# A change to a kernel

A Trainium2 kernel in Tile. Each change is traced through the code before it is run; then its result is given, and at the end why.

## The inputs

From the reference program:

~~~python
kernel_name = 'mk_gnn_resnorm_d2_gnn_r8_10e588'
~~~

The reference program's inputs, by name, type and shape:

~~~text
x: float32 [2500, 256]
src: int32 [82500]
dst: int32 [82500]
edge_type_8: int32 [82500]
edge_weight1: float32 [82500, 1]
L0_gnn_basis: float32 [2, 8, 256, 256]
L0_gnn_coeff: float32 [2, 8, 8]
L0_gnn_bias: float32 [2, 256]
L1_gnn_W_in: float32 [256, 256]
L1_gnn_b_in: float32 [256]
L1_gnn_W_agg: float32 [3, 256, 256]
L1_gnn_W_self: float32 [3, 256, 256]
L1_gnn_b_hid: float32 [3, 256]
L1_gnn_W_out: float32 [256, 256]
L1_gnn_b_out: float32 [256]
~~~

## The kernel

This version passes the check below. Lines that stand in the diff are not repeated here, as marked.

~~~python
import math
from contextlib import ExitStack
import numpy as np
import concourse.bass as bass
import concourse.tile as tile
from concourse import mybir
from concourse._compat import with_exitstack
F32 = mybir.dt.float32
F16 = mybir.dt.float16
I32 = mybir.dt.int32
AF = mybir.ActivationFunctionType
OP = mybir.AluOpType
AX = mybir.AxisListType
PSUM = bass.MemoryType.PSUM
DRAM = bass.MemoryType.DRAM
P = 128
N = 2500
E = 82500
D = 256
R = 8
B = 8
EPS = 1e-5
# ... lines 23 to 59 stand in the diff
    mv = pool.tile([P, nc.vector.BN_AGGR_DIM], F32, name="mv")
    nc.vector.bn_aggr(mv[:n], st[:n])
    sd = pool.tile([P, 1], F32, name="sd")
    nc.scalar.activation(sd[:n], mv[:n, 1:2], AF.Sqrt, bias=eps[:n])
    nc.vector.reciprocal(sd[:n], sd[:n])
    nc.vector.tensor_scalar(y[:n], y[:n], mv[:n, 0:1], sd[:n], op0=OP.subtract, op1=OP.mult)
def general(ctx, tc, x, srcT, dstT, etT, nrmT, wr_d, bias, w_in, b_in, w_agg, w_self, b_hid,
            w_out, b_out, out, x_d, h_d, x1_d):
    nc = tc.nc
    one = ctx.enter_context(tc.tile_pool(name="g_one", bufs=1))
    two = ctx.enter_context(tc.tile_pool(name="g_two", bufs=2))
    ps_s = ctx.enter_context(tc.tile_pool(name="g_ps_s", bufs=1, space=PSUM))
    ps_o = ctx.enter_context(tc.tile_pool(name="g_ps_o", bufs=1, space=PSUM))
    H = NT // 2
    iota = one.tile([P, H * P], F32, name="g_iota")
    nc.gpsimd.iota(iota, pattern=[[1, H * P]], base=0, channel_multiplier=0,
                   allow_small_or_imprecise_dtypes=True)
    iop = one.tile([P, 1], F32, name="g_iop")
    nc.gpsimd.iota(iop, pattern=[[0, 1]], base=0, channel_multiplier=1,
                   allow_small_or_imprecise_dtypes=True)
    ident = one.tile([P, P], F32, name="g_ident")
    nc.vector.tensor_scalar(ident, iota[:, :P], iop, None, op0=OP.is_equal)
    eps = one.tile([P, 1], F32, name="g_eps")
    nc.vector.memset(eps, EPS)
    zero = one.tile([P, 2 * D], F32, name="g_zero")
    nc.vector.memset(zero, 0.0)
    ones = one.tile([P, D], F32, name="g_ones")
    nc.vector.memset(ones, 1.0)
    src = one.tile([P, NCH], I32, name="g_src")
    nc.sync.dma_start(src, srcT)
    rel = one.tile([P, NCH], I32, name="g_rel")
    nc.sync.dma_start(rel, etT)
    dst_i = one.tile([P, NCH], I32, name="g_dsti")
    nc.sync.dma_start(dst_i, dstT)
    nrm = one.tile([P, NCH], F32, name="g_nrm")
    nc.sync.dma_start(nrm, nrmT)
    dst = one.tile([P, NCH], F32, name="g_dst")
    nc.vector.tensor_copy(dst, dst_i)
    dst_i = one.tile([P, NCH], I32, name="g_srcr")
    nc.vector.tensor_scalar(dst_i, src, float(R), None, op0=OP.mult)
    nc.vector.tensor_add(rel, dst_i, rel)
    W0 = one.tile([P, 2, 2, R, D], F32, name="g_W0")
    for l in range(2):
        for h in range(2):
            nc.sync.dma_start(W0[:, l, h], wr_d[l, :, h * P:(h + 1) * P].rearrange("r p o -> p r o"))
    mats = [w_in] + [w[l] for l in range(3) for w in (w_agg, w_self)] + [w_out]
    W1 = one.tile([P, len(mats), 2, D], F32, name="g_W1")
    for k, m in enumerate(mats):
        nc.sync.dma_start(W1[:, k], m.rearrange("(h p) o -> p h o", p=P))
    rows = [bias[0], bias[1], b_in, b_hid[0], b_hid[1], b_hid[2], b_out]
    bb = one.tile([P, len(rows), D], F32, name="g_bb")
    for k, m in enumerate(rows):
        nc.sync.dma_start(bb[:, k], bcast_rows(m, D))
    deg = one.tile([P, NT], F32, name="g_deg")
    def transposed(y, n):
        pt = ps_o.tile([P, 2, P], F32, name="g_pt")
        for f in range(2):
            nc.tensor.transpose(pt[:, f, :n], y[:n, f * P:(f + 1) * P], ident[:n, :n])
        yT = two.tile([P, 2, P], F32, name="g_yT")
        nc.vector.tensor_copy(yT[:, :, :n], pt[:, :, :n])
        return yT
    def segment_sum(table, ix, weights, finish):
        for half in range(2):
            acc = ps_s.tile([P, H // 2, 2 * D], F32, name="g_acc")
            for k in range(H // 2):
                nc.tensor.matmul(acc[:, k], zero[:, :P], zero, start=True, stop=False, skip_group_check=True)
            def chunk(c, n):
                m = two.tile([P, 3], F32, name="g_m")
                nc.vector.tensor_scalar(m[:n, 0:1], dst[:n, c], -float(half * H * P), None, op0=OP.add)
                if weights:
                    nc.vector.tensor_copy(m[:n, 1:2], nrm[:n, c])
                else:
                    nc.vector.memset(m[:n, 1:2], 1.0)
                v = ones
                if table is not None:
                    o = two.tile([P, 1], I32, name="g_o")
                    nc.vector.tensor_copy(o[:n], ix[:n, c])
                    v = two.tile([P, D], F32, name="g_v")
                    nc.gpsimd.indirect_dma_start(
                        out=v[:n], out_offset=None, in_=table,
                        in_offset=bass.IndirectOffsetOnAxis(ap=o[:n, 0:1], axis=0))
                S = two.tile([P, H, P], F32, name="g_S")
                nc.vector.tensor_scalar(S[:n].rearrange("p a b -> p (a b)"), iota[:n], m[:n, 0:1], m[:n, 1:2],
                                        op0=OP.is_equal, op1=OP.mult)
                for k in range(H):
                    nc.tensor.matmul(acc[:, k // 2, (k % 2) * D:(k % 2 + 1) * D], S[:n, k], v[:n],
                                     start=False, stop=False, skip_group_check=True)
            with tc.For_i(0, NCH - 1, 1) as i:
                chunk(bass.ds(i, 1), P)
            chunk(slice(NCH - 1, NCH), LAST)
            for k in range(H):
                finish(half * H + k, acc[:, k // 2, (k % 2) * D:(k % 2 + 1) * D])
    def project(h):
        for t in range(NT):
            n = rows_of(t)
            y = two.tile([P, D], F32, name="g_y")
            nc.sync.dma_start(y[:n], h[t * P:t * P + n])
            yT = transposed(y, n)
            xr = two.tile([P, R, D], F32, name="g_xr")
            for r in range(0, R, 2):
                po = ps_o.tile([P, 2, D], F32, name="g_po")
                for q in range(2):
                    for f in range(2):
                        nc.tensor.matmul(po[:n, q], yT[:, f, :n], W0[:, layer, f, r + q], start=(f == 0), stop=(f == 1))
                nc.scalar.copy(xr[:n, r:r + 2], po[:n])
            nc.sync.dma_start(x_d[t * P:t * P + n], xr[:n])
    def product(ins, n, b):
        po = ps_o.tile([P, D], F32, name="g_pm")
        for k, (yT, m) in enumerate(ins):
            for f in range(2):
                nc.tensor.matmul(po[:n], yT[:, f, :n], W1[:, m, f], start=(k + f == 0),
                                 stop=(k == len(ins) - 1 and f == 1))
        z = two.tile([P, D], F32, name="g_z")
        nc.vector.tensor_add(z[:n], po[:n], bb[:n, b])
        return z
    def end_rel(t, acc):
        n = rows_of(t)
        y = two.tile([P, D], F32, name="g_y")
        nc.vector.tensor_add(y[:n], acc[:n], bb[:n, layer])
        if layer == 0:
            nc.scalar.activation(y[:n], y[:n], AF.Relu)
            nc.sync.dma_start(h_d[0][t * P:t * P + n], y[:n])
            return
        xt = two.tile([P, D], F32, name="g_xt")
        nc.sync.dma_start(xt[:n], x[t * P:t * P + n])
        nc.vector.tensor_add(y[:n], y[:n], xt[:n])
        layernorm(nc, two, y, n, eps)
        nc.sync.dma_start(x1_d[t * P:t * P + n], y[:n])
        z = product([(transposed(y, n), 0)], n, 2)
        nc.sync.dma_start(h_d[1][t * P:t * P + n], z[:n])
    for layer in range(2):
        project(h_d[0] if layer else x)
        segment_sum(x_d.rearrange("n r o -> (n r) o"), rel, True, end_rel)
    def end_degree(t, acc):
        nc.vector.tensor_scalar(deg[:, t:t + 1], acc[:, 0:1], 1.0, None, op0=OP.max)
    segment_sum(None, None, False, end_degree)
    nc.vector.reciprocal(deg, deg)
    def end_mean(t, acc):
        n = rows_of(t)
        y = two.tile([P, D], F32, name="g_y")
        nc.vector.tensor_scalar(y[:n], acc[:n], deg[:n, t:t + 1], None, op0=OP.mult)
        aT = transposed(y, n)
        xt = two.tile([P, D], F32, name="g_xt")
        nc.sync.dma_start(xt[:n], h_d[(layer + 1) % 2][t * P:t * P + n])
        hT = transposed(xt, n)
        z = product([(aT, 1 + 2 * layer), (hT, 2 + 2 * layer)], n, 3 + layer)
        nc.scalar.activation(z[:n], z[:n], AF.Relu)
        if layer < 2:
            nc.sync.dma_start(h_d[layer % 2][t * P:t * P + n], z[:n])
            return
        q = product([(transposed(z, n), 7)], n, 6)
        xt = two.tile([P, D], F32, name="g_xt")
        nc.sync.dma_start(xt[:n], x1_d[t * P:t * P + n])
        nc.vector.tensor_add(q[:n], q[:n], xt[:n])
        layernorm(nc, two, q, n, eps)
        nc.sync.dma_start(out[t * P:t * P + n], q[:n])
# ... lines 216 to 259 stand in the diff
    import concourse.bacc as _bacc
    import concourse.tile as _tile
    from concourse import mybir as _mybir
    from concourse.bass_utils import run_bass_kernel_spmd as _run
    nc = _bacc.Bacc("TRN2", target_bir_lowering=False, num_devices=1)
    arrays, args = {}, []
    def give(name, a):
        a = np.ascontiguousarray(a)
        arrays[f"in_{name}_dram"] = a
        args.append(nc.dram_tensor(f"in_{name}_dram", a.shape, _mybir.dt.from_np(a.dtype), kind="ExternalInput").ap())
    def columns(name, fill):
        a = np.asarray(inputs[name]).reshape(E)
        if fill:
            a = np.concatenate([a, np.repeat(a[-1:], NCH * P - E)])
        else:
            a = np.pad(a, (0, NCH * P - E))
        return a.reshape(NCH, P)
    give("x", inputs["x"])
    dst = columns("dst", True)
    give("src", columns("src", False).T)
# ... lines 280 to 291 stand in the diff
    with _tile.TileContext(nc) as tc:
        gnn_kernel(tc, *args, o)
    r = _run(nc, [arrays], core_ids=[0])
    return r.results[0]["out_0_dram"]
~~~

## The check

Each version is built for the chip and then run in the instruction-level simulator with its race detector on. The run must end, and the outputs must be finite and agree with the reference within bounds. A version can fail by a data race, a semaphore race, a deadlock, NaN or inf, wrong values, a read of memory that it has not written, or a refusal by the build. The simulator fills memory that was never written with NaN and refuses most reads of bytes that still belong to an earlier tile. Tile gives a tile its slot at its first write; tiles of one tag take their slots in the order in which the code first writes them, while other ready work may be reordered; a deadlock over slots is found when the kernel is built.

## Change 1, to the kernel above

~~~diff
--- before.py
+++ after.py
@@ -23,37 +23,62 @@
 NCH = -(-E // P)
 LAST = E - (NCH - 1) * P
 NT = -(-N // P)
-WD = 7
-GC = 18
-NG = -(-NCH // GC)
-AB = 25
-NAB = N // AB
-SUB = 4
-MARGIN = 4.8
+TRI = [(0, 7), (2, 12), (5, 16)]
+QUI = [(0, 7), (2, 12), (5, 16), (9, 20), (12, 25)]
+TW, QW = 16, 25
+NTRI, NQUI = NCH // 3, NCH // 5
+assert NTRI * 3 == NCH and NQUI * 5 == NCH
+GT = 8
+NG = -(-NTRI // GT)
+NPAD = N + 28
 DB = 512
 NDB = -(-N // DB)
+SC = 32.0
+SW = 256.0
+MARGIN = 4.8
+GA = 15
+SA = 8
+GAP = 24
+LAGA = 26
+PARTS = [(0, 6), (6, 12), (12, 16)]
+BATCH = [(250, 17), (450, 15), (578, 6)]
 def rows_of(t):
     return min(P, N - t * P)
-def windows():
+def group_tiles():
     mean = E / N
+    def dev(e):
+        t = e / E
+        return MARGIN * math.sqrt((E - N) * t * (1 - t)) + 40
     lo, hi = [], []
-    for c in range(NCH):
-        e0, e1 = c * P, min(c * P + P, E) - 1
-        def dev(e):
-            t = e / E
-            return MARGIN * math.sqrt((E - N) * t * (1 - t)) + 40
-        lo.append(max(0, math.floor((e0 - dev(e0)) / mean) - 1))
-        hi.append(min(N, math.ceil((e1 + dev(e1)) / mean) + 2))
+    for g in range(NG):
+        e0, e1 = g * GT * 3 * P, min((g + 1) * GT * 3 * P, E) - 1
+        lo.append(max(0, math.floor((e0 - dev(e0)) / mean) - 1) // P)
+        hi.append((min(N, math.ceil((e1 + dev(e1)) / mean) + 2) - 1) // P)
     return lo, hi
-LO, HI = windows()
-WMAX = max(h - l for l, h in zip(LO, HI))
+TLO, THI = group_tiles()
+NB = len(TRI) + len(QUI) + 1
 def shape_constants():
-    crow = np.array([LO, [h - l for l, h in zip(LO, HI)]], np.float32)
+    g = np.arange(NCH) // (GT * 3)
+    crow = np.stack([np.array(TLO)[g] * P, np.array(THI)[g] * P])
     p = np.arange(P)
-    ccol = np.concatenate([(p % WD)[:, None], (p[:, None] % 16 == np.arange(16)[None, :])], 1)
-    return crow, ccol.astype(np.float32)
+    ccol = np.concatenate([(p % TW)[:, None], (p[:, None] % 16 == np.arange(16)[None, :])], 1)
+    cmax = np.array([b for _, b in TRI] + [b for _, b in QUI] + [P])
+    cmin = np.array([a for a, _ in TRI] + [a for a, _ in QUI] + [0])
+    return crow.astype(np.float32), ccol.astype(np.float32), np.concatenate([cmin, cmax]).astype(np.float32)
 def bcast_rows(ap, n):
     return bass.AP(tensor=ap.tensor, offset=ap.offset, ap=[[0, P], [1, n]])
+class Steps:
+    def __init__(self):
+        self.work = {}
+        self.now = -1
+    def at(self, step, fn, *args):
+        assert step > self.now
+        self.work.setdefault(step, []).append((fn, args))
+    def run_until(self, step):
+        while self.now < step:
+            self.now += 1
+            for fn, args in self.work.pop(self.now, ()):
+                fn(*args)
 def layernorm(nc, pool, y, n, eps):
     st = pool.tile([P, nc.vector.BN_STATS_DIM], F32, name="st")
     nc.vector.bn_stats(st[:n], y[:n])
@@ -216,44 +241,597 @@
     for layer in range(3):
         segment_sum(h_d[(layer + 1) % 2], src, False, end_mean)
 @with_exitstack
-def gnn_kernel(ctx, tc, x, srcT, dstT, etT, nrmT, dst0, dstk, crow, ccol,
+def gnn_kernel(ctx, tc, x, srcT, dstT, etT, nrmT, dst3, dst5, dst5q, dstk, crow, ccol, cbnd,
                basis, coeff, bias, w_in, b_in, w_agg, w_self, b_hid, w_out, b_out, out):
     nc = tc.nc
     ctx.enter_context(tc.manual_schedule())
     dram = ctx.enter_context(tc.tile_pool(name="dram", bufs=1, space=DRAM))
     wr_d = dram.tile([2, R, D, D], F32, name="wr_d")
-    h_d = [dram.tile([N, D], F32, name="h_d%d"%k) for k in range(2)]
+    h1_d = dram.tile([N, D], F32, name="h1_d")
     x1_d = dram.tile([N, D], F32, name="x1_d")
-    x_d = dram.tile([N, R, D], F32, name="x_d")
-    fl = ctx.enter_context(tc.tile_pool(name="fl", bufs=1))
-    flag = fl.tile([1, 1], I32, name="flag")
-    nc.vector.memset(flag, 1)
-    with tc.tile_pool(name="prep", bufs=1) as prep, tc.tile_pool(name="pp", bufs=2, space=PSUM) as pp:
-        ccs = prep.tile([P, 17], F32, name="ccs")
-        nc.sync.dma_start(ccs, ccol)
-        ps_t=pp
-        for l in range(2):
-            cf = prep.tile([P, R], F32, name="cf")
-            for b in range(B):
-                nc.sync.dma_start(cf[b * 16:(b + 1) * 16], bass.AP(
-                    tensor=coeff.tensor, offset=coeff.offset + l * R * B + b,
-                    ap=[[0, 16], [B, R]]))
-            mix = prep.tile([P, R, 16], F32, name="mix")
-            nc.vector.tensor_mul(mix, cf[:, :, None].to_broadcast([P, R, 16]),
-                                 ccs[:, None, 1:17].to_broadcast([P, R, 16]))
-            bs = prep.tile([P, 16, D], F32, name="bs")
-            nc.sync.dma_start(bs, basis[l].rearrange("b (i k) o -> (b i) k o", k=16))
-            wo = prep.tile([P, 16, D], F32, name="wo")
-            for k in range(8):
-                pw = ps_t.tile([P, 2, D], F32, name="pt")
-                nc.tensor.matmul(pw, mix.rearrange("p r i -> p (r i)"), bs[:, 2 * k:2 * k + 2], start=True, stop=True)
-                nc.scalar.copy(wo[:, 2 * k:2 * k + 2], pw)
-            nc.sync.dma_start(wr_d[l].rearrange("r (i k) o -> (r i) k o", k=16), wo)
-    v = nc.values_load(flag[0:1, 0:1], min_val=0, max_val=1)
+    h2_d = dram.tile([N, D], F32, name="h2_d")
+    xr_d = dram.tile([N, R, D], F32, name="xr_d")
+    part_d = dram.tile([NDB, 2, P, DB], F32, name="part_d")
+    ideg_d = dram.tile([1, N], F32, name="ideg_d")
+    fl = ctx.enter_context(tc.tile_pool(name="fl", bufs=1, side="right"))
+    NF = 2 * NT + 2 * NB + 1
+    ok = fl.tile([P, NF], F32, name="ok")
+    bad = fl.tile([P, 1], I32, name="bad")
+    with ExitStack() as fast:
+        fast_path(fast, tc, x, srcT, dstT, etT, nrmT, dst3, dst5, dst5q, dstk, crow, ccol, cbnd,
+                  basis, coeff, bias, w_in, b_in, w_agg, w_self, b_hid, w_out, b_out, out,
+                  wr_d, h1_d, x1_d, part_d, ideg_d, ok)
+    with tc.tile_pool(name="end", bufs=1) as end, tc.tile_pool(name="ps_end", bufs=1, space=PSUM) as ps_end:
+        one = end.tile([P, P], F32, name="one")
+        nc.vector.memset(one, 1.0)
+        s = end.tile([P, 1], F32, name="s")
+        nc.vector.reduce_sum(s, ok, axis=AX.X)
+        ps = ps_end.tile([P, 1], F32, name="ps")
+        nc.tensor.matmul(ps, one, s, start=True, stop=True)
+        nc.vector.tensor_scalar(bad, ps, float(2 * N + P * 2 * NB + NDB), None, op0=OP.not_equal)
+    v = nc.values_load(bad[0:1, 0:1], min_val=0, max_val=1)
     with tc.If(v > 0):
         with ExitStack() as gctx:
             general(gctx, tc, x, srcT, dstT, etT, nrmT, wr_d, bias, w_in, b_in, w_agg, w_self, b_hid,
-                    w_out, b_out, out, x_d, h_d, x1_d)
+                    w_out, b_out, out, xr_d, [h1_d, h2_d], x1_d)
+def fast_path(ctx, tc, x, srcT, dstT, etT, nrmT, dst3, dst5, dst5q, dstk, crow, ccol, cbnd,
+              basis, coeff, bias, w_in, b_in, w_agg, w_self, b_hid, w_out, b_out, out,
+              wr_d, h1_d, x1_d, part_d, ideg_d, ok):
+    nc = tc.nc
+    keep = ctx.enter_context(tc.tile_pool(name="keep", bufs=1, side="right"))
+    AT = keep.tile([P, NT, NPAD], F16, name="AT")
+    ATz = AT.rearrange("p a b -> p (a b)").bitcast(F32)
+    const = ctx.enter_context(tc.tile_pool(name="const", bufs=1))
+    idx = const.tile([P, NCH], I32, name="idx")
+    HEAD = 48
+    nc.sync.dma_start(idx[:, :HEAD], srcT[:, :HEAD])
+    ident = const.tile([P, P], F32, name="ident")
+    iota = const.tile([P, P], F32, name="iota")
+    nc.gpsimd.iota(iota, pattern=[[1, P]], base=0, channel_multiplier=0,
+                   allow_small_or_imprecise_dtypes=True)
+    iop = const.tile([P, 1], F32, name="iop")
+    nc.gpsimd.iota(iop, pattern=[[0, 1]], base=0, channel_multiplier=1,
+                   allow_small_or_imprecise_dtypes=True)
+    ccs = const.tile([P, 17], F32, name="ccs")
+    eps = const.tile([P, 1], F32, name="eps")
+    ones = const.tile([P, P], F16, name="ones")
+    l0 = ctx.enter_context(ExitStack())
+    edge = l0.enter_context(tc.tile_pool(name="edge", bufs=1))
+    gpool = l0.enter_context(tc.tile_pool(name="gpool", bufs=GA + 2))
+    spool = l0.enter_context(tc.tile_pool(name="spool", bufs=SA + 4))
+    apool = l0.enter_context(tc.tile_pool(name="apool", bufs=2))
+    rpool = l0.enter_context(tc.tile_pool(name="rpool", bufs=2))
+    ps_a = l0.enter_context(tc.tile_pool(name="ps_a", bufs=2, space=PSUM))
+    ps_t = l0.enter_context(tc.tile_pool(name="ps_t", bufs=1, space=PSUM))
+    ps_acc = l0.enter_context(tc.tile_pool(name="ps_acc", bufs=3, space=PSUM))
+    nrm = edge.tile([P, NCH], F32, name="nrm")
+    key = edge.tile([P, NCH], F32, name="key")
+    bk = edge.tile([P, NG], F32, name="bk")
+    bias_bc = edge.tile([P, 2, D], F32, name="bias_bc")
+    W = edge.tile([P, 2, R, D], F32, name="W")
+    l01 = ExitStack()
+    build = l01.enter_context(tc.tile_pool(name="build", bufs=1))
+    bwork = l01.enter_context(tc.tile_pool(name="bwork", bufs=8))
+    ps_b = l01.enter_context(tc.tile_pool(name="ps_b", bufs=2, space=PSUM))
+    iota16 = build.tile([P, NT * 13], F16, name="iota16")
+    nc.gpsimd.iota(iota16, pattern=[[1, NT * 13]], base=0, channel_multiplier=0,
+                   allow_small_or_imprecise_dtypes=True)
+    sl = build.tile([P, NCH], F32, name="sl")
+    keyA = build.tile([P, NCH], F32, name="keyA")
+    bq = build.tile([1, NQUI], I32, name="bq")
+    bmx = build.tile([P, NB], F32, name="bmx")
+    bmn = build.tile([P, NB], F32, name="bmn")
+    gathered = {}
+    def gather(layer, c, table):
+        n = P if c < NCH - 1 else LAST
+        g = gpool.tile([P, D], F32, name="g")
+        nc.gpsimd.indirect_dma_start(
+            out=g[:n], out_offset=None, in_=table,
+            in_offset=bass.IndirectOffsetOnAxis(ap=idx[:n, c:c + 1], axis=0))
+        gathered[layer, c] = g
+    for c in range(GA):
+        gather(0, c, x)
+    steps = Steps()
+    prep_ctx = ExitStack()
+    prep = prep_ctx.enter_context(tc.tile_pool(name="prep", bufs=1))
+    ti = prep.tile([P, NCH], I32, name="ti")
+    tj = prep.tile([P, NCH], I32, name="tj")
+    tb = prep.tile([P, NCH], I32, name="tb")
+    rel3 = prep.tile([P, NCH], F32, name="rel3")
+    def keys(c0, c1):
+        s = slice(c0, c1)
+        nc.sync.dma_start(ti[:, s], dstT[:, s])
+        nc.sync.dma_start(tb[:, s], bcast_rows(dst3[c0:c1], c1 - c0))
+        nc.sync.dma_start(tj[:, s], etT[:, s])
+        nc.sync.dma_start(nrm[:, s], nrmT[:, s])
+        if c0:
+            nc.sync.dma_start(idx[:, s], srcT[:, s])
+    def keys_1(c0, c1):
+        s = slice(c0, c1)
+        nc.vector.tensor_sub(rel3[:, s], ti[:, s], tb[:, s])
+        for j, (a, b) in enumerate(TRI):
+            s = slice(c0 + j, c1, 3)
+            nc.vector.tensor_scalar(key[:, s], tj[:, s], float(b - a), float(a), op0=OP.mult, op1=OP.subtract)
+        s = slice(c0, c1)
+        nc.vector.tensor_add(key[:, s], key[:, s], rel3[:, s])
+    keys(0, HEAD)
+    nc.sync.dma_start(ccs, ccol)
+    nc.vector.tensor_scalar(ident, iota, iop, None, op0=OP.is_equal)
+    keys_1(0, HEAD)
+    nc.vector.memset(eps, EPS)
+    nc.vector.memset(ones, 1.0)
+    nc.vector.memset(ok, 0.0)
+    cf = prep.tile([P, 2, R], F32, name="cf")
+    for l in range(2):
+        for b in range(B):
+            nc.scalar.dma_start(cf[b * 16:(b + 1) * 16, l], bass.AP(
+                tensor=coeff.tensor, offset=coeff.offset + l * R * B + b, ap=[[0, 16], [B, R]]))
+    mix = prep.tile([P, 2, R, 16], F32, name="mix")
+    nc.vector.tensor_mul(mix, cf[:, :, :, None].to_broadcast([P, 2, R, 16]),
+                         ccs[:, None, None, 1:17].to_broadcast([P, 2, R, 16]))
+    def w_load(l, q):
+        bs = prep.tile([P, 2, D], F32, name="bs", bufs=4)
+        nc.sync.dma_start(bs, basis[l].rearrange("b (i k) o -> (b i) k o", k=16)[:, 2 * q:2 * q + 2])
+        return bs
+    def w_mix(l, q, bs):
+        wo = prep.tile([P, 2, D], F32, name="wo", bufs=2)
+        pw = ps_t.tile([P, 2, D], F32, name="pt")
+        nc.tensor.matmul(pw, mix[:, l].rearrange("p r i -> p (r i)"), bs, start=True, stop=True)
+        nc.scalar.copy(wo, pw)
+        nc.scalar.dma_start(wr_d[l].rearrange("r (i k) o -> (r i) k o", k=16)[:, 2 * q:2 * q + 2], wo)
+    def load_w(l):
+        for h in range(2):
+            nc.sync.dma_start(W[:, h], wr_d[l, :, h * P:(h + 1) * P].rearrange("r p o -> p r o"))
+    bss = [w_load(0, q) for q in range(4)]
+    keys(HEAD, NCH)
+    for q in range(8):
+        w_mix(0, q, bss[q])
+        if q < 4:
+            bss.append(w_load(0, q + 4))
+    load_w(0)
+    tk = prep.tile([P, NG], I32, name="tk")
+    def keys_2():
+        keys_1(HEAD, NCH)
+    def keys_3():
+        nc.sync.dma_start(tk, dstk)
+        nc.sync.dma_start(tb, bcast_rows(dst5, NCH))
+        nc.sync.dma_start(bq, dst5q)
+        for l in range(2):
+            nc.sync.dma_start(bias_bc[:, l], bcast_rows(bias[l], D))
+        for j in range(3):
+            v = rel3[:, j:NCH:3]
+            nc.vector.tensor_reduce(bmx[:, j:j + 1], v, axis=AX.X, op=OP.max)
+            nc.vector.tensor_reduce(bmn[:, j:j + 1], v, axis=AX.X, op=OP.min)
+    def keys_4():
+        nc.vector.tensor_scalar(tj, idx, 127, None, op0=OP.bitwise_and)
+        nc.vector.tensor_copy(sl, tj)
+        nc.vector.tensor_scalar(tj, idx, 7, None, op0=OP.logical_shift_right)
+        nc.vector.tensor_sub(rel3, ti, tb)
+        for j, (a, b) in enumerate(QUI):
+            s = slice(j, NCH, 5)
+            nc.vector.tensor_scalar(keyA[:, s], tj[:, s], float(b - a), float(a), op0=OP.mult, op1=OP.subtract)
+        nc.vector.tensor_add(keyA, keyA, rel3)
+        nc.vector.tensor_copy(bk, tk)
+        nc.vector.tensor_scalar(bk, bk, ccs[:, 0:1], None, op0=OP.add)
+    def checks_1():
+        for j in range(5):
+            v = rel3[:, j:NCH:5]
+            nc.vector.tensor_reduce(bmx[:, 3 + j:4 + j], v, axis=AX.X, op=OP.max)
+            nc.vector.tensor_reduce(bmn[:, 3 + j:4 + j], v, axis=AX.X, op=OP.min)
+        for k in range(2):
+            nc.sync.dma_start((tj, tb)[k].bitcast(F32), bcast_rows(crow[k], NCH))
+    def checks_2():
+        nc.vector.tensor_sub(rel3, ti, tj.bitcast(F32))
+        nc.vector.tensor_reduce(bmn[:, 8:9], rel3, axis=AX.X, op=OP.min)
+        nc.vector.tensor_sub(rel3, ti, tb.bitcast(F32))
+        nc.vector.tensor_reduce(bmx[:, 8:9], rel3, axis=AX.X, op=OP.max)
+        bnd = prep.tile([P, 2 * NB], F32, name="bnd")
+        nc.sync.dma_start(bnd, bcast_rows(cbnd, 2 * NB))
+        nc.vector.tensor_tensor(ok[:, 2 * NT:2 * NT + NB], bmn, bnd[:, :NB], op=OP.is_ge)
+        nc.vector.tensor_tensor(ok[:, 2 * NT + NB:2 * NT + 2 * NB], bmx, bnd[:, NB:], op=OP.is_lt)
+    NZ = NT * NPAD // 2
+    ZA = 8
+    def zero(k):
+        n = NZ // ZA
+        (nc.vector.memset(ATz[:, k * n:(k + 1) * n], 0.0) if k % 3 == 2 else
+         nc.scalar.memzero(ATz[:, k * n:(k + 1) * n]))
+    for k in range(ZA):
+        steps.at(2 + 2 * k, zero, k)
+    steps.at(4, keys_2)
+    steps.at(8, keys_3)
+    steps.at(20, keys_4)
+    w2 = []
+    for q in range(8):
+        steps.at(60 + 4 * q, lambda q=q: w2.append(w_load(1, q)))
+        steps.at(66 + 4 * q, lambda q=q: w_mix(1, q, w2[q]))
+    steps.at(100, checks_1)
+    steps.at(110, checks_2)
+    steps.at(112, prep_ctx.close)
+    pbs, ohs_, ohd_ = {}, {}, {}
+    def count_hot(c):
+        n = P if c < NCH - 1 else LAST
+        a, b = QUI[c % 5]
+        w = b - a
+        ohs_[c] = ohs = bwork.tile([P, P], F16, name="ohs")
+        nc.vector.tensor_scalar(ohs[:n], iota16[:n, :P], sl[:n, c:c + 1], None, op0=OP.is_equal)
+        ohd_[c] = ohd = bwork.tile([P, NT * 13], F16, name="ohd")
+        nc.vector.tensor_scalar(ohd[:n, :NT * w], iota16[:n, :NT * w], keyA[:n, c:c + 1], None, op0=OP.is_equal)
+    def count_mm(c):
+        n = P if c < NCH - 1 else LAST
+        q, j = divmod(c, 5)
+        a, b = QUI[j]
+        if j == 0:
+            pbs[q] = ps_b.tile([P, NT, QW], F32, name="pb")
+        nc.tensor.matmul(pbs[q][:, :, a:b], ohs_.pop(c)[:n],
+                         ohd_.pop(c)[:n, :NT * (b - a)].rearrange("p (s d) -> p s d", s=NT),
+                         start=(j == 0), stop=(j == 4), skip_group_check=True)
+    def count_add(q):
+        v = nc.vector.value_load(bq[0:1, q:q + 1], min_val=0, max_val=N)
+        s = AT[:, :, bass.ds(v, QW)]
+        nc.vector.tensor_add(s, s, pbs.pop(q))
+    for c in range(NCH):
+        steps.at(c + LAGA, count_hot, c)
+        steps.at(c + LAGA + 3, count_mm, c)
+        if c % 5 == 4:
+            steps.at(c + LAGA + 5, count_add, c // 5)
+    tiles_of, first_group, last_group = [], {}, {}
+    for g in range(NG):
+        tiles_of.append(range(TLO[g], THI[g] + 1))
+        for t in tiles_of[-1]:
+            first_group.setdefault(t, g)
+            last_group[t] = g
+    def l0_layer(layer, s0, table, finalize):
+        acc, agg, S_, psA_ = {}, {}, {}, {}
+        def hot(c):
+            n = P if c < NCH - 1 else LAST
+            a, b = TRI[c % 3]
+            S_[c] = S = spool.tile([P, R * 11], F32, name="S")
+            nc.vector.tensor_scalar(S[:n, :R * (b - a)], iota[:n, :R * (b - a)], key[:n, c:c + 1],
+                                    nrm[:n, c:c + 1], op0=OP.is_equal, op1=OP.mult)
+        def scatter(c):
+            n = P if c < NCH - 1 else LAST
+            k, j = divmod(c, 3)
+            a, b = TRI[j]
+            g, bank, bt = k // GT, k // 2, k % 2
+            if k % GT == 0 and j == 0:
+                agg[g] = apool.tile([P, 2 * R, P], F32, name="agg")
+            if bt == 0 and j == 0:
+                psA_[bank] = ps_a.tile([P, 2, 2 * R, TW], F32, name="psA")
+            G, S = gathered.pop((layer, c)), S_.pop(c)
+            for h in range(2):
+                nc.tensor.matmul(psA_[bank][:, bt, h * R:(h + 1) * R, a:b], G[:n, h * P:(h + 1) * P],
+                                 S[:n, :R * (b - a)].rearrange("p (r d) -> p r d", r=R),
+                                 start=(bt == 0 and j == 0 and h == 0), stop=(j == 2), skip_group_check=True)
+            if j == 2 and (bt == 1 or k == NTRI - 1):
+                o = (k % GT - bt) * TW
+                nc.scalar.copy(agg[g][:, :, o:o + (bt + 1) * TW].rearrange("p i (t d) -> p t i d", d=TW),
+                               psA_.pop(bank)[:, :bt + 1])
+        def transform(g, part, m, st):
+            if part == 0:
+                st["pt"] = ps_t.tile([P, D], F32, name="pt")
+            for i in range(part * 4, part * 4 + 4):
+                nc.tensor.matmul(st["pt"][:m], agg[g][:, i, :m], W[:, i // R, i % R],
+                                 start=(i == 0), stop=(i == 2 * R - 1))
+            if part == 3:
+                agg.pop(g)
+        def select(g, m, st):
+            for t in tiles_of[g]:
+                st[t] = sel = rpool.tile([P, P], F32, name="sel", bufs=6)
+                nc.vector.tensor_scalar(sel[:m], iota[:m], bk[:m, g:g + 1], -float(P * t),
+                                        op0=OP.subtract, op1=OP.is_equal)
+        def rows(g, m, st):
+            st["rows"] = rpool.tile([P, D], F32, name="rows")
+            nc.scalar.copy(st["rows"][:m], st["pt"][:m])
+        def spread(g, m, st):
+            for t in tiles_of[g]:
+                if g == first_group[t]:
+                    acc[t] = ps_acc.tile([P, D], F32, name="acc")
+                nc.tensor.matmul(acc[t], st[t][:m], st["rows"][:m], start=(g == first_group[t]),
+                                 stop=(g == last_group[t]))
+        for c in range(NCH):
+            s = s0 + c
+            if c + GA < NCH:
+                steps.at(s, gather, layer, c + GA, table)
+            if c + SA < NCH:
+                steps.at(s, hot, c + SA)
+            steps.at(s, scatter, c)
+        end = 0
+        for g in range(NG):
+            m = min(GT, NTRI - g * GT) * TW
+            e = s0 + min((g + 1) * GT * 3, NCH) - 1
+            if g == 0 and layer == 0:
+                e += 8
+            st = {}
+            for part in range(4):
+                steps.at(e + 2 + part, transform, g, part, m, st)
+            steps.at(e + 4, select, g, m, st)
+            steps.at(e + 6, rows, g, m, st)
+            steps.at(e + 7, spread, g, m, st)
+            for t in tiles_of[g]:
+                if g == last_group[t]:
+                    end = max(end, finalize(e + 8, t, acc))
+        return hot, end
+    def finish_1(s, t, acc):
+        n = rows_of(t)
+        st = {}
+        def a():
+            st["h"] = h = rpool.tile([P, D], F32, name="hrow")
+            nc.vector.tensor_add(h[:n], acc.pop(t)[:n], bias_bc[:n, 0])
+        def b():
+            nc.scalar.activation(st["h"][:n], st["h"][:n], AF.Relu)
+            nc.sync.dma_start(h1_d[t * P:t * P + n], st["h"][:n])
+        steps.at(s, a)
+        steps.at(s + 1, b)
+        return s + 1
+    hot, end1 = l0_layer(0, 0, x, finish_1)
+    for c in range(SA):
+        hot(c)
+    S1 = NCH + GAP
+    assert end1 < S1 - 2
+    steps.run_until(end1)
+    hp = ctx.enter_context(tc.tile_pool(name="hp", bufs=1, side="right"))
+    hl = [hp.tile([P, NT, 2, D], F16, name="hl0"), None]
+    l02 = ExitStack()
+    env = {}
+    def open_2():
+        l01.close()
+        env["one"] = l02.enter_context(tc.tile_pool(name="l02a", bufs=1))
+        env["work"] = l02.enter_context(tc.tile_pool(name="work", bufs=2))
+        env["ps_m"] = l02.enter_context(tc.tile_pool(name="ps_m", bufs=1, space=PSUM))
+        env["ps_p"] = l02.enter_context(tc.tile_pool(name="ps_p", bufs=1, space=PSUM))
+        env["Win"] = Win = env["one"].tile([P, 2, D], F32, name="Win")
+        nc.sync.dma_start(Win, w_in.rearrange("(h p) o -> p h o", p=P))
+        env["bin"] = bin_bc = env["one"].tile([P, D], F32, name="bin_bc")
+        nc.sync.dma_start(bin_bc, bcast_rows(b_in, D))
+    def layernorm(pool, y, n, okc, low):
+        st = pool.tile([P, nc.vector.BN_STATS_DIM], F32, name="st")
+        nc.vector.bn_stats(st[:n], y[:n])
+        mv = pool.tile([P, nc.vector.BN_AGGR_DIM], F32, name="mv")
+        nc.vector.bn_aggr(mv[:n], st[:n])
+        sd = pool.tile([P, 1], F32, name="sd")
+        nc.scalar.activation(sd[:n], mv[:n, 1:2], AF.Sqrt, bias=eps[:n])
+        nc.vector.tensor_scalar(ok[:n, okc:okc + 1], mv[:n, 1:2], 2.0 ** -10 if low else 1e30, None,
+                                op0=OP.is_gt if low else OP.is_lt)
+        def rest():
+            nc.vector.reciprocal(sd[:n], sd[:n])
+            nc.vector.tensor_scalar(y[:n], y[:n], mv[:n, 0:1], sd[:n], op0=OP.subtract, op1=OP.mult)
+        return rest
+    def finish_2(s, t, acc):
+        n = rows_of(t)
+        d0 = t * P
+        st = {}
+        def fetch():
+            st["x"] = xt = env["work"].tile([P, D], F32, name="xt")
+            nc.sync.dma_start(xt[:n], x[d0:d0 + n])
+        def a():
+            work = env["work"]
+            st["y"] = y = work.tile([P, D], F32, name="y")
+            nc.vector.tensor_add(y[:n], acc.pop(t)[:n], bias_bc[:n, 1])
+            nc.vector.tensor_add(y[:n], y[:n], st["x"][:n])
+            st["ln"] = layernorm(work, y, n, t, True)
+        def b():
+            st["ln"]()
+            nc.sync.dma_start(x1_d[d0:d0 + n], st["y"][:n])
+        def c():
+            st["pT"] = pT = env["ps_m"].tile([P, 2, P], F32, name="pm")
+            for f in range(2):
+                nc.tensor.transpose(pT[:, f, :n], st["y"][:n, f * P:(f + 1) * P], ident[:n, :n])
+        def d():
+            st["xT"] = xT = env["work"].tile([P, 2, P], F32, name="xT")
+            nc.scalar.copy(xT[:, :, :n], st["pT"][:, :, :n])
+        def e():
+            st["ph"] = ph = env["ps_m"].tile([P, D], F32, name="pm")
+            for f in range(2):
+                nc.tensor.matmul(ph[:n], st["xT"][:, f, :n], env["Win"][:, f], start=(f == 0), stop=(f == 1))
+        def f():
+            st["h"] = h32 = env["work"].tile([P, D], F32, name="h32")
+            nc.vector.tensor_add(h32[:n], st["ph"][:n], env["bin"][:n])
+            nc.scalar.mul(hl[0][:n, t, 0], h32[:n], SC)
+        def g():
+            nc.vector.scalar_tensor_tensor(hl[0][:n, t, 1], st["h"][:n], SC, hl[0][:n, t, 0],
+                                           op0=OP.mult, op1=OP.subtract)
+        steps.at(s - 3, fetch)
+        for k, fn in enumerate((a, b, c, d, e, f, g)):
+            steps.at(s + k, fn)
+        return s + 6
+    def degree(j):
+        d0, w = j * DB, min(DB, N - j * DB)
+        st = {}
+        def mm(k):
+            if k == 0:
+                st["pd"] = env["ps_m"].tile([P, DB], F32, name="pm")
+            for s in range(4 * k, 4 * k + 4):
+                nc.tensor.matmul(st["pd"][:, :w], ones, AT[:, s, d0:d0 + w], start=(s == 0), stop=(s == NT - 1))
+        def fin():
+            dg = env["work"].tile([1, DB], F32, name="dg", bufs=1)
+            nc.vector.tensor_scalar(dg[:, :w], st["pd"][:1, :w], 1.0, None, op0=OP.max)
+            mx = env["work"].tile([1, 1], F32, name="mx")
+            nc.vector.tensor_reduce(mx, dg[:, :w], axis=AX.X, op=OP.max)
+            st["ok"] = okd = env["work"].tile([1, 1], F32, name="okd")
+            nc.vector.tensor_scalar(okd, mx, 2048.0, None, op0=OP.is_lt)
+            c = 2 * NT + 2 * NB
+            nc.vector.tensor_add(ok[:1, c:c + 1], ok[:1, c:c + 1], okd)
+            nc.vector.reciprocal(dg[:, :w], dg[:, :w])
+            nc.sync.dma_start(ideg_d[:, d0:d0 + w], dg[:, :w])
+        s0 = S1 + 60 + 26 * j
+        for k in range(5):
+            steps.at(s0 + k, mm, k)
+        steps.at(s0 + 6, fin)
+    def early(b, u):
+        j, h = divmod(u, 2)
+        d0, w = j * DB, min(DB, N - j * DB)
+        t0, t1 = PARTS[b]
+        st = {}
+        def mm(ts, first, last):
+            if first:
+                st["p"] = env["ps_p"].tile([P, DB], F32, name="pp")
+                if b:
+                    st["old"] = env["work"].tile([P, DB], F32, name="old")
+                    nc.sync.dma_start(st["old"][:, :w], part_d[j, h, :, :w])
+            for t in ts:
+                for q in range(2):
+                    nc.tensor.matmul(st["p"][:, :w], hl[0][:, t, q, h * P:(h + 1) * P], AT[:, t, d0:d0 + w],
+                                     start=(t == t0 and q == 0), stop=(t == t1 - 1 and q == 1))
+        def fin():
+            new = st["old"] if b else env["work"].tile([P, DB], F32, name="old")
+            if b:
+                nc.vector.tensor_add(new[:, :w], st["p"][:, :w], new[:, :w])
+            else:
+                nc.vector.tensor_copy(new[:, :w], st["p"][:, :w])
+            nc.sync.dma_start(part_d[j, h, :, :w], new[:, :w])
+        s, gap = BATCH[b]
+        s += S1 + u * gap
+        half = (t0 + t1) // 2
+        steps.at(s, mm, range(t0, half), True, False)
+        steps.at(s + 1, mm, range(half, t1), False, True)
+        steps.at(s + 3, fin)
+    steps.at(NCH + LAGA + 8, open_2)
+    for j in range(NDB):
+        degree(j)
+    for b in range(len(PARTS)):
+        for u in range(2 * NDB):
+            early(b, u)
+    load_w(1)
+    for c in range(GA):
+        gather(1, c, h1_d)
+    hot, end2 = l0_layer(1, S1, h1_d, finish_2)
+    for c in range(SA):
+        hot(c)
+    steps.run_until(max(end2, max(steps.work)))
+    l02.close()
+    l0.close()
+    lp = ctx.enter_context(tc.tile_pool(name="lp", bufs=1))
+    lw = ctx.enter_context(tc.tile_pool(name="lw", bufs=2))
+    ps_g = ctx.enter_context(tc.tile_pool(name="ps_g", bufs=2, space=PSUM))
+    ps_w = ctx.enter_context(tc.tile_pool(name="ps_w", bufs=1, space=PSUM))
+    ps_x = ctx.enter_context(tc.tile_pool(name="ps_x", bufs=2, space=PSUM))
+    hT = lp.tile([P, 2, 2, NT * P], F16, name="hT")
+    hl[1] = lp.tile([P, NT, 2, D], F16, name="hl1")
+    id16 = lp.tile([P, P], F16, name="id16")
+    nc.vector.tensor_copy(id16, ident)
+    Wm = lp.tile([P, 7, 2, 2, D], F16, name="Wm")
+    for k, m in enumerate([w_self[0], w_agg[0], w_self[1], w_agg[1], w_self[2], w_agg[2], w_out]):
+        wt = lw.tile([P, 2, D], F32, name="wt")
+        nc.sync.dma_start(wt, m.rearrange("(h p) o -> p h o", p=P))
+        nc.scalar.mul(Wm[:, k, 0], wt, SW)
+        nc.vector.scalar_tensor_tensor(Wm[:, k, 1], wt, SW, Wm[:, k, 0], op0=OP.mult, op1=OP.subtract)
+    bh = lp.tile([P, 3, 2], F32, name="bh")
+    with nc.allow_non_contiguous_dma(reason="bias vectors by partition"):
+        nc.sync.dma_start(bh, b_hid.rearrange("l (h p) -> p l h", p=P))
+    nc.vector.tensor_scalar(bh, bh, SC, None, op0=OP.mult)
+    bo_bc = lp.tile([P, D], F32, name="bo_bc")
+    nc.sync.dma_start(bo_bc, bcast_rows(b_out, D))
+    def block(j):
+        return j * DB, min(DB, N - j * DB)
+    def first_hT(t):
+        n = rows_of(t)
+        px = ps_x.tile([P, 2, 2, P], F16, name="px")
+        for q in range(2):
+            for f in range(2):
+                nc.tensor.transpose(px[:, q, f, :n], hl[0][:n, t, q, f * P:(f + 1) * P], id16[:n, :n])
+        (nc.scalar.copy if t % 2 else nc.vector.tensor_copy)(hT[:, :, :, t * P:t * P + n], px[:, :, :, :n])
+    def aggregate(l, j, pg, ss, s_first):
+        d0, w = block(j)
+        for s in ss:
+            k = rows_of(s)
+            for h in range(2):
+                for q in range(2):
+                    nc.tensor.matmul(pg[:, h, :w], hl[l % 2][:k, s, q, h * P:(h + 1) * P], AT[:k, s, d0:d0 + w],
+                                     start=(s == s_first and q == 0), stop=(s == NT - 1 and q == 1))
+    def fetch(l, j):
+        d0, w = block(j)
+        idg = lw.tile([P, DB], F32, name="idg")
+        nc.sync.dma_start(idg[:, :w], bcast_rows(ideg_d[0, d0:d0 + w], w))
+        olds = None
+        if l == 0:
+            olds = []
+            for h in range(2):
+                old = lw.tile([P, DB], F32, name="old")
+                nc.sync.dma_start(old[:, :w], part_d[j, h, :, :w])
+                olds.append(old)
+        return idg, olds
+    def mean(l, j, pg, fetched):
+        d0, w = block(j)
+        idg, olds = fetched
+        agh = lw.tile([P, 2, 2, DB], F16, name="agh", bufs=1)
+        for h in range(2):
+            ag = lw.tile([P, DB], F32, name="ag")
+            if olds:
+                nc.vector.tensor_add(ag[:, :w], pg[:, h, :w], olds[h][:, :w])
+                nc.vector.tensor_mul(ag[:, :w], ag[:, :w], idg[:, :w])
+            else:
+                nc.vector.tensor_mul(ag[:, :w], pg[:, h, :w], idg[:, :w])
+            nc.scalar.copy(agh[:, 0, h, :w], ag[:, :w])
+            nc.vector.tensor_sub(agh[:, 1, h, :w], ag[:, :w], agh[:, 0, h, :w])
+        return agh
+    def weigh(l, j, agh):
+        d0, w = block(j)
+        pw = ps_w.tile([P, 2, DB], F32, name="pw")
+        for o in range(2):
+            k = 0
+            for mat, mov in ((2 * l, hT[:, :, :, d0:d0 + w]), (2 * l + 1, agh[:, :, :, :w])):
+                for f in range(2):
+                    for a, b in ((0, 0), (0, 1), (1, 0)):
+                        nc.tensor.matmul(pw[:, o, :w], Wm[:, mat, a, f, o * P:(o + 1) * P], mov[:, b, f],
+                                         start=(k == 0), stop=(k == 11))
+                        k += 1
+        for o in range(2):
+            h32 = lw.tile([P, DB], F32, name="h32")
+            nc.scalar.activation(h32[:, :w], pw[:, o, :w], AF.Relu, bias=bh[:, l, o:o + 1], scale=1.0 / SW)
+            nc.scalar.copy(hT[:, 0, o, d0:d0 + w], h32[:, :w])
+            nc.vector.tensor_sub(hT[:, 1, o, d0:d0 + w], h32[:, :w], hT[:, 0, o, d0:d0 + w])
+    def turn(l, j):
+        d0, w = block(j)
+        for t in range(d0 // P, -(-(d0 + w) // P)):
+            n = rows_of(t)
+            if l < 2:
+                px = ps_x.tile([P, 2, 2, P], F16, name="px")
+                for q in range(2):
+                    for f in range(2):
+                        nc.tensor.transpose(px[:n, q, f], hT[:, q, f, t * P:t * P + n], id16)
+                (nc.scalar.copy if t % 2 else nc.vector.tensor_copy)(
+                    hl[(l + 1) % 2][:n, t], px[:n].rearrange("p q f n -> p q (f n)"))
+                continue
+            px = ps_x.tile([P, D], F32, name="px")
+            k = 0
+            for f in range(2):
+                for a, b in ((0, 0), (1, 0), (0, 1)):
+                    nc.tensor.matmul(px[:n], hT[:, a, f, t * P:t * P + n], Wm[:, 6, b, f],
+                                     start=(k == 0), stop=(k == 5))
+                    k += 1
+            xr = lw.tile([P, D], F32, name="xr")
+            nc.sync.dma_start(xr[:n], x1_d[t * P:t * P + n])
+            nc.vector.tensor_add(xr[:n], xr[:n], bo_bc[:n])
+            nc.vector.scalar_tensor_tensor(xr[:n], px[:n], 1.0 / (SC * SW), xr[:n], op0=OP.mult, op1=OP.add)
+            layernorm(lw, xr, n, NT + t, False)()
+            nc.sync.dma_start(out[t * P:t * P + n], xr[:n])
+    pgs, fet = {}, {}
+    s_early = PARTS[-1][1]
+    for t in range(NT):
+        first_hT(t)
+    todo = [(l, j) for l in range(3) for j in range(NDB)]
+    fet[todo[0]] = fetch(*todo[0])
+    ag_of = {}
+    for i, (l, j) in enumerate(todo):
+        if i + 1 < len(todo):
+            fet[todo[i + 1]] = fetch(*todo[i + 1])
+        first = s_early if l == 0 else 0
+        pg = ps_g.tile([P, 2, DB], F32, name="pg")
+        prev = todo[i - 1] if i else None
+        if l and j == 0:
+            aggregate(l, j, pg, range(0, 12), 0)
+            weigh(*prev, ag_of.pop(prev))
+            aggregate(l, j, pg, range(12, 16), 0)
+            turn(*prev)
+            aggregate(l, j, pg, range(16, NT), 0)
+        else:
+            aggregate(l, j, pg, range(first, NT), first)
+            if prev:
+                weigh(*prev, ag_of.pop(prev))
+                turn(*prev)
+        ag_of[l, j] = mean(l, j, pg, fet.pop((l, j)))
+    weigh(*todo[-1], ag_of.pop(todo[-1]))
+    turn(*todo[-1])
 _INS = ['L0_gnn_basis', 'L0_gnn_coeff', 'L0_gnn_bias', 'L1_gnn_W_in', 'L1_gnn_b_in', 'L1_gnn_W_agg',
         'L1_gnn_W_self', 'L1_gnn_b_hid', 'L1_gnn_W_out', 'L1_gnn_b_out']
 def kernel(**inputs):
@@ -280,12 +858,14 @@
     give("dst", dst.T)
     give("edge_type_8", columns("edge_type_8", False).T)
     give("edge_weight1", columns("edge_weight1", False).T)
-    give("dst0", dst[:, 0])
-    first = np.concatenate([dst[:, 0], np.repeat(dst[-1:, 0], NG * GC - NCH)])
-    give("dstk", np.repeat(first.reshape(NG, GC), WD, axis=1).T)
-    crow, ccol = shape_constants()
-    give("crow", crow)
-    give("ccol", ccol)
+    first = dst[:, 0]
+    give("dst3", np.repeat(first[::3], 3))
+    give("dst5", np.repeat(first[::5], 5))
+    give("dst5q", first[::5][None])
+    tri = np.concatenate([first[::3], np.repeat(first[-1:], NG * GT - NTRI)])
+    give("dstk", np.repeat(tri.reshape(NG, GT), TW, axis=1).T)
+    for name, a in zip(("crow", "ccol", "cbnd"), shape_constants()):
+        give(name, a)
     for name in _INS:
         give(name, inputs[name])
     o = nc.dram_tensor("out_0_dram", (N, D), F32, kind="ExternalOutput").ap()
~~~

### Trace

1. Hunks in order.
   - Constants: TRI/QUI windows, GT=8, NPAD=N+28, BATCH and PARTS. `windows` becomes `group_tiles`, and `Steps` is new.
   - `gnn_kernel`: new DRAM tiles h1_d, h2_d, xr_d, part_d and ideg_d; SBUF `ok` and `bad`; the flag is now computed.
   - `fast_path`: SBUF pools keep, const, edge, gpool, spool, apool, rpool, build, bwork, prep, hp, l02a, work, lp and lw. PSUM tags are psA, pt, acc, pb, pm, pp, pg, pw and px.
   - Host: dst3, dst5, dst5q, dstk and cbnd.

2. Counts. NCH=645, LAST=68, NT=20, NTRI=215, NQUI=129, so both asserts hold. NG=27 and NDB=5. dstk pads 215 to 216, reshapes to 27x8 and repeats by 16, giving [128,27], which matches `tk`. NF=40+18+1=59, and the degree column 2*NT+2*NB=58 is the last one.

3. SBUF at the start, rounded up to 32 bytes.
   - Right side: ok 256, bad 32, AT 20*2528*2=101120; together 101408.
   - Left side: const 4032, edge 23744, gpool 17*1024=17408, spool 12*352=4224, apool 16384, rpool 7168, build 6400, bwork 6400, prep 23968.
   - The total is 211136. The Trainium skill gives about 208 KiB usable, so about 1,700 bytes remain.
   - After step 112 prep goes, and hp adds 20480: 207648.
   - At step 679 l01 goes (12800), then l02a 3072 and work 14656 come: 212576. It fits by about 250 bytes.
   - The last phase: 101408+4032+20480+lp 56608+lw 26816=209344.

4. PSUM banks. First phase: psA 2, pt 1, acc 3, pb 2 = 8. Then pb goes and pm 1, pp 1 come: 8. Last phase: pg 2x2, pw 2, px 2 = 8. pb uses 500 fp32 of a bank and psA exactly 512. All fit.

5. Is every psA column written before the copy? `start` is set only for bt=0, j=0, h=0. By the Trainium skill's PSUM page this clears the bank's bits, and later matmuls overwrite clear columns and add on set ones. Windows 0..7, 2..12 and 5..16 cover 0..16 for both h. For k=214, bt=0, and the copy takes `[:, :1]` only. For pb, windows 0..7 to 12..25 cover 25 columns. No stale column is read.

6. agg slots. agg[2] is first written at about step 49 or 50. The last transform part for g=0 (e=23+8) is at 36. At g=26, m=7*16=112, exactly the columns copied. Closed.

7. pt has one slot, shared by `w_mix` and `transform`. For g=2, e=71: parts run at 73..76 and `rows` at 77. `w_mix(1,2)` falls at 66+8=74 and first writes a new pt while the old one is live. Would PE hang? If PE kept the written order, that matmul would wait for `rows`, which needs parts 1 to 3 behind it. The check states that only first writes of one tag keep their order, while other ready work may be reordered. Parts 1 to 3 write a tile that already has its slot, so they may go ahead and free it. What `manual_schedule` does to this freedom is not printed. The question stays open as a risk and shows no certain cycle.

8. pp has one slot too. BATCH 1, u=9 starts at S1+585. BATCH 2, u=1 runs at 584, 585 and fin 587. Within step 585 batch 1 was registered first, so its first write precedes the second `mm` of batch 2's u=1. This is the same shape as step 7, with the same answer. Other pairs: pm for degree runs at 60+26j to 66+26j, and finish_2's c..f at 24G+33..36. At 60, degree waits only for a VectorE read in f, which needs nothing later from PE.

9. Tiles 18 and 19 share last group 26. c18 then c19 each take pm; c19 waits for d18 on ScalarE. e18 waits for d19, and e19 for f18. No wait points back into PE. acc has 3 slots, and xt and y have 2 each, enough for the pair.

10. `old` in `lw` has 2 slots. fetch(0,1) comes before mean(0,0). The new loads wait for VectorE reads that need only pg and earlier loads, so nothing on the sync queue behind them is needed.

11. AT. NZ=25280 and 25280/8=3160, so all words are zeroed by steps 2..16. The first `count_add` is at 4+31=35. The dynamic slice reaches at most 2500+25=2525, below 2528. The last add is at 644+26+5=675, before degree at 729. Are rows 68..127 of tile 19 read by degree? Yes, and the zeroing wrote them. Aggregation uses `[:k]` for hl and AT.

12. hl[0] for `early`. Tile 5 has last group 8, ending at S1+229, before 250. Tile 11 has group 16, 421 before 450. Tile 15 has group 22, 565 before 578. Layer 0 later starts at s=16 and adds part_d. Complete and not counted twice.

13. Key reuse. `tb` and `tj` are overwritten at 8 and 20, after `keys_1` at 4; count_hot starts at 26 with keyA ready at 20. HEAD=48 is divisible by 3, so window parity holds. iota16 reaches 259, exact in fp16. idx from column 48 on is gathered from step 33 and loaded before.

14. Flag. Variance checks add 2*2500, bounds 128*18 and degree 5, matching the constant. `ok` is memset first. A miss would only run `general`, whose h_d and x_d are passed under the new names; it uses 5+3 banks.

15. Late layers. The transposes put fp16 into fp16 px. For j=0, `aggregate` takes tiles 0..15, which turns of blocks 0..3 have written; `turn(*prev)` comes before 16..19. Scaling: pw carries SC*SW, the activation divides by SW, and bh is multiplied by SC; the output divides by SC*SW. The hi/lo split drops only the lo*lo term. Every operand pair has at most one PSUM input.

16. Weighing. Space, coverage, windows and arithmetic close. The riskiest access is the pt write of `w_mix(1,2)` inside transform of g=2, with pp at 585 like it. Both close by the stated freedom to reorder ready work, and a strict order would make them a deadlock at build. The forecast is a pass, with deadlock as the main alternative.

Verdict before the run: it passes the check (chance of passing: 62 in 100).

### Result

The version deadlocked.

~~~text
DeadlockException: Deadlock detected!
Tile g_1433 (needed by I-1436, InstDMACopy from kernel.py::328) is waiting for a slot of tag 'g' (without tag= or offset=, a tile's tag is its name) of pool 'gpool' (bufs=17); all of that tag's slots are held by g_1120, g_1146, g_1160, g_1173, g_1186, g_1202, g_1225, g_1244, g_1258, g_1273, g_1287, g_1315, g_1328, g_1344, g_1359, g_1383, g_1410.
Tile pt_1373 (needed by I-1374, InstMatmult from kernel.py::379) is waiting for a slot of tag 'pt' (without tag= or offset=, a tile's tag is its name) of pool 'ps_t' (bufs=1); all of that tag's slots are held by pt_1367.
Tile S_1475 (needed by I-1476, InstTensorScalarPtr from kernel.py::489) is waiting for a slot of tag 'S' (without tag= or offset=, a tile's tag is its name) of pool 'spool' (bufs=12); all of that tag's slots are held by S_1248, S_1262, S_1277, S_1291, S_1319, S_1332, S_1348, S_1363, S_1387, S_1414, S_1437, S_1454.
If the tiles on a line above must be live at the same time, raise bufs= for their tag or give some of them another tag.
  line 872, in kernel: with _tile.TileContext(nc) as tc:
~~~

## Trying a fix

Step 7 found it: pt_1373 is the tile of `w_mix(1, 2)` at step 74, and pt_1367, holding the one slot, is group 2's transform. PE keeps the written order, so I-1374 blocks the parts that would free it. The full g and S slots follow. `pp` at 585 repeats it.

~~~diff
--- before.py
+++ after.py
@@ -42,5 +42,5 @@
 LAGA = 26
 PARTS = [(0, 6), (6, 12), (12, 16)]
-BATCH = [(250, 17), (450, 15), (578, 6)]
+BATCH = [(250, 17), (450, 13), (578, 6)]
 def rows_of(t):
     return min(P, N - t * P)
@@ -443,6 +443,6 @@
     w2 = []
     for q in range(8):
-        steps.at(60 + 4 * q, lambda q=q: w2.append(w_load(1, q)))
-        steps.at(66 + 4 * q, lambda q=q: w_mix(1, q, w2[q]))
+        steps.at(50 + 2 * q, lambda q=q: w2.append(w_load(1, q)))
+        steps.at(56 + 2 * q, lambda q=q: w_mix(1, q, w2[q]))
     steps.at(100, checks_1)
     steps.at(110, checks_2)
~~~

The mixes now run at steps 56 to 70, between group 1's `rows` at 53 and group 2's first part at 73. At most three `bs` tiles are live against four slots. Batch 1's last `pp` is used from 567 to 570, before 578, and its inputs are ready by 421. No space is added. The remaining risk is a fault in the later phases, such as a race or wrong values, which the early deadlock hid. Chance of passing: 80 in 100.

The patched version passed the check.

The pass bears out that moving the mixes off group 2's transform removes the slot cycle that the message reports. The patched version was not run on a chip. The patch cures the fault for the check and adds no ordering primitive. It gives up only the wider spacing of the layer 1 mixes and of batch 1. The `BATCH` hunk was not tested alone, so the pass does not prove it needed.

## Why change 1 failed

The deciding rule comes from the code and the message: under `tc.manual_schedule()` the written TensorE order stands, so a new tile of a one-slot tag must not be first written between the matmuls that fill the live one. Before the change the `k` loop in `prep` wrote each tile with one matmul, copied it out at once, and had two slots.

On a chip. The build stops while the instructions are being ordered, so no program exists and nothing reaches a chip.

The trace in hindsight. Step 7 found the exact pair, "`w_mix(1,2)` falls at 66+8=74", and let it go: parts 1 to 3 "may go ahead and free it". That assumed a reordering of matmuls on one engine, although `ctx.enter_context(tc.manual_schedule())` is printed in the changed `gnn_kernel`. The step called its effect not printed, and step 16 then counted the freedom as a closing fact.

Step 8 made the same error on "pp". Batch 2's u=1 opens its tile at S1+584. At S1+585 batch 1's u=9, registered earlier, asks for the single slot ahead of u=1's second `mm`. By the same rule this is a second cycle; no run showed it, because the build stopped at pt and the patched version changed both places at once. There batch 1's u=9 runs from S1+567 to S1+570, before batch 2 starts.

Of the eight mix steps, 66 to 94, only 74 falls inside a transform span.

Step 6 also misdates a write, harmlessly. `scatter` copies into `agg[g]` only when `j == 2 and (bt == 1 or k == NTRI - 1)`, so agg[2] is first written at k=17, c=53, not at step 49 or 50; that is still after 36.

To carry over. When a manually scheduled kernel spreads one PSUM tile's matmuls over several steps, list every first write by TensorE of another tile that needs the same slot and check that none falls between the tile's first matmul and its last, including the registration order within a shared step. A first write after the last matmul but before the last read only waits, as long as no reader of the old tile needs TensorE work written behind it. With more slots the same holds once tiles that are each between their first matmul and their last fill them all.
